# A change to a kernel

A Trainium2 kernel in Tile for eight cores. Each change is traced through the code before it is run; then its result is given, and at the end why.

## The inputs

From the reference program:

~~~python
kernel_name = 'mk_adaln_d1_jaxref_r4_f33fa8'
_drawn_inputs = setup_float32
def setup_float32(seed: int=0):
    np.random.seed(seed)
    _w = jnp.asarray
    def _L0_attn_setup():
        import jax, jax.numpy as jnp
        import numpy as np
        B, T, C, H = (4, 1024, 512, 16)
        Dh = C // H
        def _feature_map(x):
            return jax.nn.elu(x) + 1.0
        key = jax.random.key(0)
        ks = jax.random.split(key, 7)
        s = 0.02
        return {'x': jax.random.normal(ks[0], (B, T, C), dtype=jnp.float32), 'cos': jax.random.uniform(ks[1], (T, Dh), dtype=jnp.float32), 'sin': jax.random.uniform(ks[2], (T, Dh), dtype=jnp.float32), 'Wq': jax.random.normal(ks[3], (C, C), dtype=jnp.float32) * s, 'Wk': jax.random.normal(ks[4], (C, C), dtype=jnp.float32) * s, 'Wv': jax.random.normal(ks[5], (C, C), dtype=jnp.float32) * s, 'Wo': jax.random.normal(ks[6], (C, C), dtype=jnp.float32) * s}
    _L0_attn_in = _L0_attn_setup()
    def _L0_ffn_setup():
        import jax, jax.numpy as jnp
        import numpy as np
        IN_F, OUT_F = (512, 512)
        N_EXPERTS, RANK, TOP_K = (8, 128, 2)
        key = jax.random.key(0)
        k_x, k_r, k_a, k_b = jax.random.split(key, 4)
        hidden_states = jax.random.normal(k_x, (4, 1024, IN_F), dtype=jnp.float32)
        router_w = jax.random.normal(k_r, (IN_F, N_EXPERTS), dtype=jnp.float32) * IN_F ** (-0.5)
        Wa = jax.random.normal(k_a, (N_EXPERTS, IN_F, RANK), dtype=jnp.float32) * IN_F ** (-0.5)
        Wb = jax.random.normal(k_b, (N_EXPERTS, RANK, OUT_F), dtype=jnp.float32) * RANK ** (-0.5)
        return {'hidden_states': hidden_states, 'router_w': router_w, 'Wa': Wa, 'Wb': Wb}
    _L0_ffn_in = _L0_ffn_setup()
    _L0_c = _w((lambda *s: np.random.randn(*s).astype(np.float32) * 0.05)(2, 512))
    _L0_wmod = _w((lambda *s: np.random.randn(*s).astype(np.float32) * 0.05)(512, 6 * 512) * 512 ** (-0.5))
    _d = {'L0_attn_x': _L0_attn_in['x'], 'L0_attn_cos': _L0_attn_in['cos'], 'L0_attn_sin': _L0_attn_in['sin'], 'L0_attn_Wq': _L0_attn_in['Wq'], 'L0_attn_Wk': _L0_attn_in['Wk'], 'L0_attn_Wv': _L0_attn_in['Wv'], 'L0_attn_Wo': _L0_attn_in['Wo'], 'L0_ffn_router_w': _L0_ffn_in['router_w'], 'L0_ffn_Wa': _L0_ffn_in['Wa'], 'L0_ffn_Wb': _L0_ffn_in['Wb'], 'L0_c': _L0_c, 'L0_wmod': _L0_wmod}
    _x0 = _d['L0_attn_x']
    _d['L0_attn_x'] = jax.random.normal(jax.random.fold_in(jax.random.key(0), 1), (2, 1024, 512), dtype=_x0.dtype)
    del _x0
    return _d
def setup_float32(seed=0):
    import zlib
    import numpy as np
    out = dict(_drawn_inputs(seed))
    spreads = {}
    factors = {'L0_attn_Wq': 8.0, 'L0_attn_Wk': 8.0, 'L0_attn_Wv': 6.904, 'L0_attn_Wo': 7.57}
    for name, (base, spread) in spreads.items():
        noise = np.random.default_rng([zlib.crc32(name.encode()), seed]).standard_normal(out[name].shape)
        drawn = base * np.exp(spread * noise) if base else spread * noise
        out[name] = jnp.asarray(drawn.astype(out[name].dtype))
    for name, factor in factors.items():
        out[name] = (out[name] * factor).astype(out[name].dtype)
    return out
def setup_inputs():
    return {k: jnp.asarray(v).astype(jnp.bfloat16) for k, v in setup_float32(0).items()}
~~~

## The kernel

This version passes the check below.

~~~python
import numpy as np
from concourse import mybir, bass
from concourse.libnrt import PhysicalAddress, get_dma_mask_from_physical, logical_to_physical_core_id
F32 = mybir.dt.float32
BF = mybir.dt.bfloat16
ALU = mybir.AluOpType
ACT = mybir.ActivationFunctionType
NE = 8
def input_shard_spec():
    return {
        "L0_attn_x": ("core_a", ("core_b", "hbm"), None),
        "L0_wmod": (None, ("core_a", "core_b", "hbm")),
        "L0_attn_Wq": (("core_b", "hbm"), None),
        "L0_attn_Wk": (("core_b", "hbm"), None),
        "L0_attn_Wv": (("core_b", "hbm"), None),
        "L0_attn_Wo": (None, ("core_b", "hbm")),
        "L0_ffn_Wa": (("core_b", "hbm"), None, None),
        "L0_ffn_Wb": (("core_b", "hbm"), None, None),
    }
def _phys(arm, rank):
    base = arm.logical - arm.logical % 8
    return logical_to_physical_core_id((base + rank) % 128, arm.node_id_4, trn_type="TRN2")
def _engines(src, dst, free, n):
    ok = get_dma_mask_from_physical(src, dst) & free
    es = [e for e in range(16) if ok >> e & 1][:n]
    return sum(1 << e for e in es)
def kernel(tc, ins, outs):
    nc = tc.nc
    out = outs[0].rearrange("b t f -> (b t) f")
    pid = nc.sync.partition_id()
    from contextlib import ExitStack
    PE, DVE, AC, POOL, SP = (nc.tensor, nc.vector, nc.scalar, nc.gpsimd, nc.sync)
    with ExitStack() as st:
        sb = st.enter_context(tc.sbuf_pool(name="sb", bufs=1))
        wk = st.enter_context(tc.sbuf_pool(name="wk", bufs=2))
        pp = st.enter_context(tc.psum_pool(name="pp", bufs=6))
        px = st.enter_context(tc.psum_pool(name="px", bufs=1))
        E = mybir.EngineType
        def ps(shape, dt=F32):
            return pp.tile(shape, dt, name="ps", tag="ps")
        c2 = sb.tile([2, 512], BF, name="c2")
        xt = sb.tile([128, 2, 512], BF, name="xt")
        wm = sb.tile([128, 4, 384], BF, name="wm")
        Ws = {nm: sb.tile([128, 512], BF, name="Ws" + nm) for nm in "kvq"}
        Ws["o"] = sb.tile([128, 4, 128], BF, name="Wso")
        WTs = {nm: sb.tile([128, 512], BF, name="WTs" + nm) for nm in "kvqo"}
        WT = {nm: sb.tile([128, 4, 512], BF, name="WT" + nm) for nm in "kvqo"}
        rw = sb.tile([128, 4, 8], BF, name="rw")
        was = sb.tile([128, 2, 4, 128], BF, name="was")
        wbs = sb.tile([128, 2, 512], BF, name="wbs")
        wbgs = sb.tile([128, 2, 512], BF, name="wbgs")
        wa = sb.tile([128, 4, 2, 4, 128], BF, name="wa")
        wbg = sb.tile([128, 4, 2, 512], BF, name="wbg")
        mall = sb.tile([128, 24], F32, name="mall")
        kvall = sb.tile([128, 4, 132], BF, name="kvall")
        recv = [sb.tile([128, 7, 512], BF, name=f"recv{t}") for t in range(2)]
        x1 = [px.tile([128, 512], F32, name=f"x1{t}") for t in range(2)]
        st.enter_context(tc.manual_schedule(engines={E.PE, E.DVE, E.Activation, E.SP, E.Pool}))
        def load_w(nm):
            src = ins["L0_attn_W" + nm]
            return SP.dma_start(out=Ws[nm][:], in_=src.rearrange("(n p) f -> p n f", p=128) if nm == "o" else src[:, :])
        def after(inst, other):
            tc.add_manual_dep(inst.ins, other.ins.name, mybir.DependencyInfo(mybir.DependencyClass.Sync, mybir.DependencyReason.DATA), reason="dma order")
        SP.dma_start(out=c2[:], in_=ins["L0_c"][:, :])
        load_w("k")
        SP.dma_start(out=xt[:], in_=ins["L0_attn_x"][0].rearrange("(n p) f -> p n f", p=128))
        SP.dma_start(out=wm[:], in_=ins["L0_wmod"].rearrange("(n p) f -> p n f", p=128))
        for nm in "vq":
            load_w(nm)
        ident = sb.tile([128, 128], BF, name="ident")
        POOL.memset(ident[:], 0.0)
        POOL.affine_select(
            out=ident[:], in_=ident[:], compare_op=ALU.not_equal, fill=1.0, base=0,
            pattern=[[-1, 128]], channel_multiplier=1)
        warm = sb.tile([128, 1], F32, name="warm")
        DVE.memset(warm[:], 0.0)
        AC.activation(warm[:], warm[:], ACT.Exp)
        ones = sb.tile([128, 1], BF, name="ones")
        DVE.memset(ones[:], 1.0)
        mone = sb.tile([128, 1], F32, name="mone")
        DVE.memset(mone[:], -1.0)
        one1 = sb.tile([1, 512], BF, name="one1")
        DVE.memset(one1[:], 1.0)
        mhalf = sb.tile([128, 2], F32, name="mhalf")
        DVE.memset(mhalf[:], -0.5)
        epsr = sb.tile([2, 16], BF, name="epsr")
        eps_hi = 2.0 ** -20
        onesr = sb.tile([2, 128], BF, name="onesr")
        DVE.memset(onesr[:], 1.0)
        DVE.memset(epsr[:], float(1e-6 - eps_hi))
        DVE.memset(epsr[0:1, :], eps_hi)
        va = [sb.tile([128, 16, 33], BF, name=f"va{t}") for t in range(2)]
        for t in range(2):
            DVE.memset(va[t][:, :, 32:33], 1.0)
        hmask = sb.tile([128, 4], F32, name="hmask")
        DVE.memset(hmask[:], 0.0)
        for hb in range(4):
            DVE.memset(hmask[32 * hb:32 * hb + 32, hb:hb + 1], 1.0)
        bdn = [sb.tile([128, 2, 4, 32], BF, name=f"bdn{i}") for i in range(2)]
        bdd = sb.tile([128, 4, 4], BF, name="bdd")
        def warmup(n):
            for _ in range(n):
                PE.matmul(x1[1][:, 0:128], ident[:], ident[:], start=True, stop=True)
        def warmup2(n):
            if n:
                p = ps([128, 128])
                for _ in range(n):
                    PE.matmul(p[:], ident[:], ident[:], start=True, stop=True)
        cc = st.enter_context(tc.collective(
            replica_groups=[list(range(8))],
            shared_outs=[mall[:], kvall[:], recv[0][:], recv[1][:], wa[:], wbg[:]] + [WT[nm][:] for nm in "kvqo"], sems=12))
        s_mod, s_kv, s_wa, s_wb, *rest = cc.sems
        s_w = dict(zip("kvqo", rest[:4]))
        s_o = rest[4:]
        def share(arm, src, slot, sem):
            r = arm.logical % 8
            free = 0xFFFF
            transfers = []
            for q in range(4):
                dst = _phys(arm, r - r % 4 + q)
                pa = PhysicalAddress.from_phys(dst)
                m = _engines(arm.pa.phys, dst, free, 4)
                free &= ~m
                transfers.append(bass.RemoteDMATransfer(
                    dma_engine_mask=m, srcs=[src],
                    dsts=[bass.Dst(slot(r % 4), rid=arm.pa.rid, pnc=pa.pnc, write_sem=sem.sem)]))
            cc.remote_dma_fused(transfers)
        def wshare(arm, nm):
            share(arm, WTs[nm][:], lambda r: WT[nm][:, r, :], s_w[nm])
        def wtrans(nm, eng):
            pw = ps([128, 4, 128], BF)
            for n in range(4):
                src = Ws["o"][:, n, :] if nm == "o" else Ws[nm][:, n * 128:(n + 1) * 128]
                PE.transpose(pw[:, n, :], src, ident[:])
            dst = WTs[nm][:].rearrange("p (n f) -> p n f", n=4)
            if eng is DVE:
                DVE.tensor_copy(out=dst, in_=pw[:])
            else:
                return AC.copy(out=dst, in_=pw[:])
        def wrhs(nm, n):
            if nm == "o":
                return WT[nm][:, n, :]
            return WT[nm][:].rearrange("p r (n f) -> p r n f", n=4)[:, :, n, :]
        warmup(12)
        pc = ps([128, 4, 2], BF)
        for n in range(4):
            PE.transpose(pc[:, n, :], c2[:, n * 128:(n + 1) * 128], ident[:2, :2])
        warmup(3)
        cT = sb.tile([128, 4, 2], F32, name="cT")
        DVE.tensor_copy(out=cT[:], in_=pc[:])
        th = sb.tile([128, 4, 2], F32, name="th")
        AC.activation(th[:], cT[:], ACT.Exp, scale=-1.0)
        DVE.tensor_scalar(out=th[:], in0=th[:], scalar1=1.0, scalar2=None, op0=ALU.add)
        DVE.reciprocal(out=th[:], in_=th[:])
        sT = sb.tile([128, 4, 2], BF, name="sT")
        DVE.tensor_tensor(out=sT[:], in0=th[:], in1=cT[:], op=ALU.mult)
        wtrans("k", DVE)
        warmup(13)
        mv = sb.tile([128, 2, 2], F32, name="mv")
        rs1 = [sb.tile([128, 1], F32, name=f"rs1{t}") for t in range(2)]
        def ln1_stats(t):
            b6 = wk.tile([128, 6], F32, name="b6")
            DVE.bn_stats(out=b6[:], in_=xt[:, t, :])
            DVE.bn_aggr(out=mv[:, t, :], in_=b6[:])
        def ln1_rstd(t):
            POOL.tensor_scalar(out=rs1[t][:], in0=mv[:, t, 1:2], scalar1=1e-5, scalar2=None, op0=ALU.add)
            POOL.tensor_tensor(out=rs1[t][:], in0=rs1[t][:], in1=mhalf[:, 0:1], op=ALU.pow)
        ln1_stats(0)
        ln1_stats(1)
        pm = ps([128, 3, 2])
        for i in range(3):
            for n in range(4):
                PE.matmul(pm[:, i, :], wm[:, n, i * 128:(i + 1) * 128], sT[:, n, :], start=n == 0, stop=n == 3)
        mods = sb.tile([128, 2, 4, 3], F32, name="mods")
        DVE.tensor_copy(
            out=mods[:], in_=pm[:].rearrange("p i b -> p b i").unsqueeze(2).to_broadcast([128, 2, 4, 3]))
        wtrans("v", AC)
        qev = wtrans("q", AC)
        warmup(10)
        for arm in tc.SwitchCoreId([E.Pool]):
            wshare(arm, "k")
            ln1_rstd(0)
            inc = cc.remote_dma_broadcast_einops(
                mall[:], mods[:].rearrange("p b s i -> p (b s i)"), remote_sem=s_mod, rearrange="R p (S c) -> S p (R c)")
            ln1_rstd(1)
            wshare(arm, "v")
            wshare(arm, "q")
        after(load_w("o"), qev)
        SP.dma_start(out=wbs[:], in_=ins["L0_ffn_Wb"].rearrange("e r o -> r e o"))
        SP.dma_start(out=rw[:], in_=ins["L0_ffn_router_w"].rearrange("(n p) e -> p n e", p=128))
        for e in range(2):
            SP.dma_start(out=was[:, e], in_=ins["L0_ffn_Wa"][e].rearrange("(n p) r -> p n r", p=128))
        pt = [ps([128, 2, 256], BF) for _ in range(2)]
        def ln1_norm(t):
            xn = wk.tile([128, 512], BF, name="xn")
            DVE.tensor_scalar(out=xn[:], in0=xt[:, t, :], scalar1=mv[:, t, 0:1], scalar2=rs1[t][:], op0=ALU.subtract, op1=ALU.mult)
            for n in range(4):
                PE.transpose(pt[n % 2][:, n // 2, t * 128:(t + 1) * 128], xn[:, n * 128:(n + 1) * 128], ident[:])
        ln1_norm(0)
        ln1_norm(1)
        cc.wait_inc(s_mod, inc, acquire=[mall[:]])
        md = sb.tile([128, 24], F32, name="md")
        DVE.tensor_scalar(out=md[:, 4:8], in0=mall[:, 4:8], scalar1=1.0, scalar2=None, op0=ALU.add)
        hT = [sb.tile([128, 256], BF, name=f"hT{n}") for n in range(4)]
        for n in range(4):
            if n % 2 == 0:
                DVE.tensor_scalar(out=hT[n][:], in0=pt[0][:, n // 2, :], scalar1=md[:, 4 + n:5 + n], scalar2=mall[:, n:n + 1], op0=ALU.mult, op1=ALU.add)
            else:
                AC.activation(hT[n][:], pt[1][:, n // 2, :], ACT.Identity, scale=md[:, 4 + n:5 + n], bias=mall[:, n:n + 1])
        def elu1(dst, src, shape, nm):
            e = wk.tile(shape, BF, name="e" + nm)
            AC.activation(e[:], src, ACT.Exp, bias=mone[:])
            DVE.scalar_tensor_tensor(out=dst, in0=e[:], scalar=1.0, in1=src, op0=ALU.min, op1=ALU.max)
        kk = [sb.tile([128, 512], BF, name=f"kk{t}") for t in range(2)]
        def proj(nm, t):
            p = ps([128, 512])
            if nm == "k":
                PE.matmul(p[:], one1[:, 0:128], one1[:], start=True, stop=False)
            for n in range(4):
                PE.matmul(p[:], hT[n][:, t * 128:(t + 1) * 128], wrhs(nm, n), start=n == 0 and nm != "k", stop=n == 3)
            return p
        def kmul(t):
            for h in range(16):
                hb = h % 4
                PE.matmul(pkv[32 * hb:32 * hb + 32, h // 4, :], kk[t][:, h * 32:h * 32 + 32], va[t][:, h, :],
                          start=t == 0 and h < 4, stop=t == 1, tile_position=(0, 32 * hb), skip_group_check=True)
        def qproj(m2):
            pq = ps([128, 2, 256])
            for i in range(2):
                PE.matmul(pq[:, i, :], one1[:, 0:128], one1[:, 0:256], start=True, stop=False)
                m = m2 * 2 + i
                for n in range(4):
                    PE.matmul(pq[:, i, :], WT["q"][:, m, n * 128:(n + 1) * 128], hT[n][:], start=False, stop=n == 3)
            return pq
        def vcopy(t, pv):
            AC.copy(out=va[t][:, :, 0:32], in_=pv[:].rearrange("p (h e) -> p h e", e=32))
        cc.wait_inc(s_w["k"], 16, acquire=[WT["k"][:]])
        pk0 = proj("k", 0)
        elu1(kk[0][:], pk0[:], [128, 512], "k")
        pk1 = proj("k", 1)
        DVE.tensor_scalar(out=md[:, 16:20], in0=mall[:, 16:20], scalar1=1.0, scalar2=None, op0=ALU.add)
        g2 = mall[:].rearrange("p (a s) -> p a s", a=2)[:, :, 8:12]
        sg = sb.tile([128, 2, 4], F32, name="sg")
        ab = sb.tile([128, 2, 4], F32, name="ab")
        DVE.tensor_scalar(out=sg[:], in0=g2, scalar1=0.0, scalar2=2.0, op0=ALU.is_ge, op1=ALU.mult)
        DVE.tensor_scalar(out=sg[:], in0=sg[:], scalar1=-1.0, scalar2=None, op0=ALU.add)
        DVE.scalar_tensor_tensor(out=ab[:], in0=g2, scalar=-1.0, in1=g2, op0=ALU.mult, op1=ALU.max)
        DVE.scalar_tensor_tensor(out=md[:].rearrange("p (a s) -> p a s", a=2)[:, :, 8:12], in0=ab[:], scalar=0.25, in1=sg[:], op0=ALU.max, op1=ALU.mult)
        gbb = sb.tile([128, 4], BF, name="gbb")
        DVE.tensor_copy(out=gbb[:], in_=md[:, 20:24])
        elu1(kk[1][:], pk1[:], [128, 512], "k")
        cc.wait_inc(s_w["v"], 16, acquire=[WT["v"][:]])
        pv0 = proj("v", 0)
        vcopy(0, pv0)
        pv1 = proj("v", 1)
        vcopy(1, pv1)
        pkv = ps([128, 4, 33])
        kmul(0)
        qT = [sb.tile([128, 2, 256], BF, name=f"qT{i}") for i in range(2)]
        cc.wait_inc(s_w["q"], 16, acquire=[WT["q"][:]])
        pq0 = qproj(0)
        pg = ps([128, 512])
        for n in range(4):
            PE.matmul(pg[:, n * 128:(n + 1) * 128], gbb[:, n:n + 1].to_broadcast([128, 128]), ident[:], start=True, stop=True)
        kmul(1)
        for m in range(4):
            DVE.tensor_scalar(out=Ws["o"][:, m, :], in0=Ws["o"][:, m, :], scalar1=md[:, 8 + m:9 + m], scalar2=None, op0=ALU.mult)
        kvs = sb.tile([128, 132], BF, name="kvs")
        DVE.tensor_copy(out=kvs[:], in_=pkv[:].rearrange("p j e -> p (j e)"))
        wtrans("o", AC)
        gbc = sb.tile([128, 512], BF, name="gbc")
        AC.copy(out=gbc[:], in_=pg[:])
        for e in range(2):
            DVE.tensor_tensor(out=wbgs[:, e, :], in0=wbs[:, e, :], in1=gbc[:], op=ALU.mult)
        for arm in tc.SwitchCoreId([E.Pool]):
            share(arm, kvs[:], lambda r: kvall[:, r, :], s_kv)
            wshare(arm, "o")
            share(arm, was[:], lambda r: wa[:, r], s_wa)
            share(arm, wbgs[:], lambda r: wbg[:, r], s_wb)
        elu1(qT[0][:], pq0[:], [128, 2, 256], "q")
        pq1 = qproj(1)
        elu1(qT[1][:], pq1[:], [128, 2, 256], "q")
        cc.wait_inc(s_kv, 16, acquire=[kvall[:]])
        pks = ps([128, 4, 33])
        for r in range(4):
            PE.matmul(pks[:].rearrange("p j e -> p (j e)"), ident[:], kvall[:, r, :], start=r == 0, stop=r == 3)
        DVE.tensor_tensor(out=bdd[:], in0=pks[:, :, 32:33].to_broadcast([128, 4, 4]),
                          in1=hmask[:].unsqueeze(1).to_broadcast([128, 4, 4]), op=ALU.mult)
        for i in range(2):
            DVE.tensor_tensor(out=bdn[i][:], in0=pks[:, 2 * i:2 * i + 2, 0:32].unsqueeze(2).to_broadcast([128, 2, 4, 32]),
                              in1=hmask[:].unsqueeze(1).unsqueeze(3).to_broadcast([128, 2, 4, 32]), op=ALU.mult)
        S = [dict(), dict()]
        def attn_pe(t):
            s = S[t]
            ts = slice(t * 128, (t + 1) * 128)
            s["den"] = ps([128, 16])
            s["num"] = ps([128, 4, 4, 32])
            for j in range(4):
                PE.matmul(s["den"][:, 4 * j:4 * j + 4], onesr[:], epsr[:, 0:4], start=True, stop=False)
                PE.matmul(s["den"][:, 4 * j:4 * j + 4], qT[j // 2][:, j % 2, ts], bdd[:, j, :], start=False, stop=True)
            for j in range(4):
                PE.matmul(s["num"][:, j, :, :].rearrange("p a b -> p (a b)"), qT[j // 2][:, j % 2, ts], bdn[j // 2][:, j % 2, :, :].rearrange("p a b -> p (a b)"), start=True, stop=True)
        def attn_dve(t):
            s = S[t]
            rz = wk.tile([128, 16], F32, name="rz")
            DVE.reciprocal(out=rz[:], in_=s["den"][:])
            s["att"] = []
            for h in range(2):
                a = wk.tile([128, 2, 128], BF, name=f"att{h}")
                DVE.tensor_tensor(out=a[:].rearrange("p j (a b) -> p j a b", b=32), in0=s["num"][:, 2 * h:2 * h + 2, :, :],
                                  in1=rz[:, 8 * h:8 * h + 8].rearrange("p (j a) -> p j a", a=4).unsqueeze(3).to_broadcast([128, 2, 4, 32]), op=ALU.mult)
                s["att"].append(a)
        def attn_tr(t):
            s = S[t]
            s["attT"] = []
            for h in range(2):
                p = ps([128, 2, 128], BF)
                for i in range(2):
                    PE.transpose(p[:, i, :], s["att"][h][:, i, :], ident[:])
                a = wk.tile([128, 2, 128], BF, name=f"attT{h}")
                if h == 0:
                    AC.copy(out=a[:], in_=p[:])
                else:
                    DVE.tensor_copy(out=a[:], in_=p[:])
                s["attT"].append(a)
        def wo_pe(t):
            s = S[t]
            PE.matmul(x1[t][:], ident[:], xt[:, t, :], start=True, stop=False)
            for n in range(4):
                PE.matmul(x1[t][:], s["attT"][n // 2][:, n % 2, :], wrhs("o", n), start=False, stop=n == 3)
        def ln2_stats(t):
            s = S[t]
            b6 = wk.tile([128, 6], F32, name="b6b")
            DVE.bn_stats(out=b6[:], in_=x1[t][:])
            s["mv"] = wk.tile([128, 2], F32, name="mvb")
            DVE.bn_aggr(out=s["mv"][:], in_=b6[:])
        def ln2_center(t):
            s = S[t]
            s["xc"] = wk.tile([128, 512], BF, name="xc")
            AC.activation(s["xc"][:], x1[t][:], ACT.Identity, scale=-1.0, bias=s["mv"][:, 0:1])
        def ln2_rstd(t):
            s = S[t]
            s["rs"] = wk.tile([128, 1], F32, name="rs2")
            POOL.tensor_scalar(out=s["rs"][:], in0=s["mv"][:, 1:2], scalar1=1e-5, scalar2=None, op0=ALU.add)
            POOL.tensor_tensor(out=s["rs"][:], in0=s["rs"][:], in1=mhalf[:, 0:1], op=ALU.pow)
        def ln2_norm(t):
            s = S[t]
            dg = wk.tile([128, 128], BF, name="dg")
            DVE.tensor_scalar(out=dg[:], in0=ident[:], scalar1=s["rs"][:], scalar2=-1.0, op0=ALU.mult, op1=ALU.mult)
            s["pt2"] = [ps([128, 2, 128]) for _ in range(2)]
            for n in range(4):
                PE.matmul(s["pt2"][n // 2][:, n % 2, :], s["xc"][:, n * 128:(n + 1) * 128], dg[:], start=True, stop=True)
        def h2_evac(t):
            s = S[t]
            s["h2"] = [wk.tile([128, 2, 128], BF, name=f"h2{h}") for h in range(2)]
            for n in (0, 2, 1, 3):
                if n < 2:
                    DVE.tensor_scalar(out=s["h2"][0][:, n, :], in0=s["pt2"][0][:, n, :], scalar1=md[:, 16 + n:17 + n], scalar2=mall[:, 12 + n:13 + n], op0=ALU.mult, op1=ALU.add)
                else:
                    AC.activation(s["h2"][1][:, n - 2, :], s["pt2"][1][:, n - 2, :], ACT.Identity, scale=md[:, 16 + n:17 + n], bias=mall[:, 12 + n:13 + n])
        def router_pe(t):
            s = S[t]
            s["pr"] = ps([128, 136])
            for n in range(4):
                PE.matmul(s["pr"][:, 0:8], s["h2"][n // 2][:, n % 2, :], rw[:, n, :], start=n == 0, stop=n == 3)
            for n in range(4):
                PE.matmul(s["pr"][:, 8:136], s["h2"][n // 2][:, n % 2, :], s["h2"][n // 2][:, n % 2, :], start=n == 0, stop=n == 3)
        def ha_pe(t, g):
            s = S[t]
            p = ps([128, 4, 128])
            for i in range(4):
                e = g * 4 + i
                for n in range(4):
                    PE.matmul(p[:, i, :], wa[:, e // 2, e % 2, n, :], s["h2"][n // 2][:, n % 2, :], start=n == 0, stop=n == 3)
            s.setdefault("pha", []).append(p)
            s.setdefault("ha", [])
        def ha_evac(t, g):
            s = S[t]
            h = wk.tile([128, 4, 128], BF, name=f"ha{g}")
            AC.copy(out=h[:], in_=s["pha"][g][:])
            s["ha"].append(h)
        def router_a(t):
            s = S[t]
            s["ss"] = wk.tile([128, 1], F32, name="ss")
            dgm = wk.tile([128, 128], F32, name="dgm")
            DVE.scalar_tensor_tensor(out=dgm[:], in0=s["pr"][:, 8:136], scalar=1.0, in1=ident[:], op0=ALU.mult, op1=ALU.mult, accum_out=s["ss"][:])
            DVE.tensor_scalar(out=s["ss"][:], in0=s["ss"][:], scalar1=1e-24, scalar2=None, op0=ALU.max)
            s["rn"] = wk.tile([128, 1], F32, name="rn")
            POOL.tensor_tensor(out=s["rn"][:], in0=s["ss"][:], in1=mhalf[:, 0:1], op=ALU.pow)
            s["m8"] = wk.tile([128, 8], F32, name="m8")
            DVE.max(out=s["m8"][:], in_=s["pr"][:, 0:8])
            s["df"] = wk.tile([128, 8], F32, name="df")
            DVE.tensor_scalar(out=s["df"][:], in0=s["pr"][:, 0:8], scalar1=s["m8"][:, 0:1], scalar2=None, op0=ALU.subtract)
        def router_b(t):
            s = S[t]
            s["ex"] = wk.tile([128, 8], F32, name="ex")
            AC.activation(s["ex"][:], s["df"][:], ACT.Exp, scale=s["rn"][:])
        def router_c(t):
            s = S[t]
            wgt = wk.tile([128, 8], F32, name="wgt")
            sm = wk.tile([128, 1], F32, name="sm")
            DVE.scalar_tensor_tensor(out=wgt[:], in0=s["pr"][:, 0:8], scalar=s["m8"][:, 1:2], in1=s["ex"][:], op0=ALU.is_ge, op1=ALU.mult, accum_out=sm[:])
            rsm = wk.tile([128, 1], F32, name="rsm")
            DVE.reciprocal(out=rsm[:], in_=sm[:])
            s["comb"] = wk.tile([128, 8], BF, name="comb")
            DVE.tensor_scalar(out=s["comb"][:], in0=wgt[:], scalar1=rsm[:], scalar2=None, op0=ALU.mult)
        def comb_pe(t):
            s = S[t]
            s["pcb"] = []
            for g in range(2):
                p = ps([128, 4, 128])
                for i in range(4):
                    e = g * 4 + i
                    PE.matmul(p[:, i, :], s["comb"][:, e:e + 1].to_broadcast([128, 128]), ident[:], start=True, stop=True)
                s["pcb"].append(p)
        def gt_dve(t):
            s = S[t]
            s["gT"] = []
            for g in range(2):
                gT = wk.tile([128, 4, 128], BF, name=f"gT{g}")
                DVE.tensor_tensor(out=gT[:], in0=s["pcb"][g][:], in1=s["ha"][g][:], op=ALU.mult)
                s["gT"].append(gT)
        def wb_pe(t):
            s = S[t]
            for e in range(8):
                PE.matmul(x1[t][:], s["gT"][e // 4][:, e % 4, :], wbg[:, e // 2, e % 2, :], start=False, stop=e == 7, skip_group_check=True)
        o = [sb.tile([128, 512], BF, name=f"o{t}") for t in range(2)]
        def o_evac(t):
            AC.copy(out=o[t][:], in_=x1[t][:])
        def send(t):
            near, far = s_o[2 * t:2 * t + 2]
            for arm in tc.SwitchCoreId([E.Pool]):
                r = arm.logical % 8
                if r == 0:
                    cc.wait_inc(near, 3 * 16, acquire=[recv[t][:, 0:3, :]])
                    cc.wait_inc(far, 4 * 8, acquire=[recv[t][:, 3:7, :]])
                else:
                    dst = _phys(arm, 0)
                    m = _engines(arm.pa.phys, dst, 0xFFFF, 16)
                    cc.remote_dma(recv[t][:, r - 1, :], o[t][:], remote_sem=near if r < 4 else far, pid=PhysicalAddress.from_phys(dst).pnc,
                                  routing_id=arm.pa.rid, dma_engine_mask=m)
            on = out.rearrange("(r n p) f -> n p r f", n=2, p=128)[t]
            SP.dma_start(out=on[:, 0, :], in_=o[t][:], cond=pid == 0, cond_hint=True)
            SP.dma_start(out=on[:, 1:4, :], in_=recv[t][:, 0:3, :], cond=pid == 0, cond_hint=True)
            SP.dma_start(out=on[:, 4:8, :], in_=recv[t][:, 3:7, :], cond=pid == 0, cond_hint=True)
        cc.wait_inc(s_w["o"], 16, acquire=[WT["o"][:]])
        cc.wait_inc(s_wa, 16, acquire=[wa[:]])
        cc.wait_inc(s_wb, 16, acquire=[wbg[:]])
        attn_pe(0)
        attn_pe(1)
        attn_dve(0)
        attn_tr(0)
        attn_dve(1)
        wo_pe(0)
        attn_tr(1)
        wo_pe(1)
        ln2_stats(0)
        ln2_rstd(0)
        ln2_center(0)
        warmup2(8)
        ln2_norm(0)
        ln2_stats(1)
        ln2_rstd(1)
        h2_evac(0)
        ln2_center(1)
        router_pe(0)
        ha_pe(0, 0)
        ln2_norm(1)
        ha_pe(0, 1)
        router_a(0)
        h2_evac(1)
        ha_evac(0, 0)
        router_b(0)
        router_pe(1)
        router_c(0)
        ha_evac(0, 1)
        comb_pe(0)
        ha_pe(1, 0)
        router_a(1)
        gt_dve(0)
        router_b(1)
        ha_evac(1, 0)
        ha_pe(1, 1)
        wb_pe(0)
        router_c(1)
        ha_evac(1, 1)
        o_evac(0)
        send(0)
        comb_pe(1)
        gt_dve(1)
        wb_pe(1)
        o_evac(1)
        send(1)
~~~

## The check

Each version is built for the chip and then run in the instruction-level simulator with its race detector on. The run must end, and the outputs must be finite and agree with the reference within bounds. A version can fail by a data race, a semaphore race, a deadlock, NaN or inf, wrong values, a read of memory that it has not written, or a refusal by the build. The simulator fills memory that was never written with NaN and refuses most reads of bytes that still belong to an earlier tile. Tile gives a tile its slot at its first write; tiles of one tag take their slots in the order in which the code first writes them, while other ready work may be reordered; a deadlock over slots is found when the kernel is built. The race detector takes semaphore waits and drains, with what follows from them, as order. Queue order serves between TensorE's matmuls and transposes, except in the row-tile case below; on another engine it does not order a compute instruction's write after an earlier compute instruction's read, whatever the distance. It also counts as data races, when nothing orders them, two engines on one PSUM bank and 32-partition quadrant, reads included; two matmuls from different row tiles of one tiling mode into one bank and quadrant; and two Pool instructions in which different Q7 cores both read or both write the same 16 partitions, the cores being counted from each operand's start partition. A wait on an engine's compute instruction covers its earlier compute instructions. Most reads of SBUF or PSUM bytes last written under another tensor's name are refused, padding included.

## Change 1, to the kernel above

~~~diff
--- before.py
+++ after.py
@@ -53,7 +53,7 @@
         wbg = sb.tile([128, 4, 2, 512], BF, name="wbg")
         mall = sb.tile([128, 24], F32, name="mall")
         kvall = sb.tile([128, 4, 132], BF, name="kvall")
-        recv = [sb.tile([128, 7, 512], BF, name=f"recv{t}") for t in range(2)]
+        recv = [sb.tile([128, 8, 512], BF, name="recv0")] + [sb.tile([128, 8, 256], BF, name=f"recv1{h}") for h in range(2)]
         x1 = [px.tile([128, 512], F32, name=f"x1{t}") for t in range(2)]
         st.enter_context(tc.manual_schedule(engines={E.PE, E.DVE, E.Activation, E.SP, E.Pool}))
         def load_w(nm):
@@ -62,8 +62,8 @@
         def after(inst, other):
             tc.add_manual_dep(inst.ins, other.ins.name, mybir.DependencyInfo(mybir.DependencyClass.Sync, mybir.DependencyReason.DATA), reason="dma order")
         SP.dma_start(out=c2[:], in_=ins["L0_c"][:, :])
+        SP.dma_start(out=xt[:], in_=ins["L0_attn_x"][0].rearrange("(n p) f -> p n f", p=128))
         load_w("k")
-        SP.dma_start(out=xt[:], in_=ins["L0_attn_x"][0].rearrange("(n p) f -> p n f", p=128))
         SP.dma_start(out=wm[:], in_=ins["L0_wmod"].rearrange("(n p) f -> p n f", p=128))
         for nm in "vq":
             load_w(nm)
@@ -108,7 +108,7 @@
                     PE.matmul(p[:], ident[:], ident[:], start=True, stop=True)
         cc = st.enter_context(tc.collective(
             replica_groups=[list(range(8))],
-            shared_outs=[mall[:], kvall[:], recv[0][:], recv[1][:], wa[:], wbg[:]] + [WT[nm][:] for nm in "kvqo"], sems=12))
+            shared_outs=[mall[:], kvall[:], recv[0][:], recv[1][:], recv[2][:], wa[:], wbg[:]] + [WT[nm][:] for nm in "kvqo"], sems=14))
         s_mod, s_kv, s_wa, s_wb, *rest = cc.sems
         s_w = dict(zip("kvqo", rest[:4]))
         s_o = rest[4:]
@@ -154,8 +154,9 @@
         DVE.reciprocal(out=th[:], in_=th[:])
         sT = sb.tile([128, 4, 2], BF, name="sT")
         DVE.tensor_tensor(out=sT[:], in0=th[:], in1=cT[:], op=ALU.mult)
-        wtrans("k", DVE)
-        warmup(13)
+        warmup(6)
+        wtrans("k", AC)
+        warmup(6)
         mv = sb.tile([128, 2, 2], F32, name="mv")
         rs1 = [sb.tile([128, 1], F32, name=f"rs1{t}") for t in range(2)]
         def ln1_stats(t):
@@ -178,11 +179,11 @@
         qev = wtrans("q", AC)
         warmup(10)
         for arm in tc.SwitchCoreId([E.Pool]):
+            ln1_rstd(0)
             wshare(arm, "k")
-            ln1_rstd(0)
+            ln1_rstd(1)
             inc = cc.remote_dma_broadcast_einops(
                 mall[:], mods[:].rearrange("p b s i -> p (b s i)"), remote_sem=s_mod, rearrange="R p (S c) -> S p (R c)")
-            ln1_rstd(1)
             wshare(arm, "v")
             wshare(arm, "q")
         after(load_w("o"), qev)
@@ -224,14 +225,11 @@
                 hb = h % 4
                 PE.matmul(pkv[32 * hb:32 * hb + 32, h // 4, :], kk[t][:, h * 32:h * 32 + 32], va[t][:, h, :],
                           start=t == 0 and h < 4, stop=t == 1, tile_position=(0, 32 * hb), skip_group_check=True)
-        def qproj(m2):
-            pq = ps([128, 2, 256])
-            for i in range(2):
-                PE.matmul(pq[:, i, :], one1[:, 0:128], one1[:, 0:256], start=True, stop=False)
-                m = m2 * 2 + i
-                for n in range(4):
-                    PE.matmul(pq[:, i, :], WT["q"][:, m, n * 128:(n + 1) * 128], hT[n][:], start=False, stop=n == 3)
-            return pq
+        def qproj(pq, m2, i):
+            PE.matmul(pq[:, i, :], one1[:, 0:128], one1[:, 0:256], start=True, stop=False)
+            m = m2 * 2 + i
+            for n in range(4):
+                PE.matmul(pq[:, i, :], WT["q"][:, m, n * 128:(n + 1) * 128], hT[n][:], start=False, stop=n == 3)
         def vcopy(t, pv):
             AC.copy(out=va[t][:, :, 0:32], in_=pv[:].rearrange("p (h e) -> p h e", e=32))
         cc.wait_inc(s_w["k"], 16, acquire=[WT["k"][:]])
@@ -258,15 +256,18 @@
         kmul(0)
         qT = [sb.tile([128, 2, 256], BF, name=f"qT{i}") for i in range(2)]
         cc.wait_inc(s_w["q"], 16, acquire=[WT["q"][:]])
-        pq0 = qproj(0)
-        pg = ps([128, 512])
-        for n in range(4):
-            PE.matmul(pg[:, n * 128:(n + 1) * 128], gbb[:, n:n + 1].to_broadcast([128, 128]), ident[:], start=True, stop=True)
+        pq0 = ps([128, 2, 256])
+        qproj(pq0, 0, 0)
         kmul(1)
         for m in range(4):
             DVE.tensor_scalar(out=Ws["o"][:, m, :], in0=Ws["o"][:, m, :], scalar1=md[:, 8 + m:9 + m], scalar2=None, op0=ALU.mult)
         kvs = sb.tile([128, 132], BF, name="kvs")
         DVE.tensor_copy(out=kvs[:], in_=pkv[:].rearrange("p j e -> p (j e)"))
+        qproj(pq0, 0, 1)
+        elu1(qT[0][:], pq0[:], [128, 2, 256], "q")
+        pg = ps([128, 512])
+        for n in range(4):
+            PE.matmul(pg[:, n * 128:(n + 1) * 128], gbb[:, n:n + 1].to_broadcast([128, 128]), ident[:], start=True, stop=True)
         wtrans("o", AC)
         gbc = sb.tile([128, 512], BF, name="gbc")
         AC.copy(out=gbc[:], in_=pg[:])
@@ -277,9 +278,13 @@
             wshare(arm, "o")
             share(arm, was[:], lambda r: wa[:, r], s_wa)
             share(arm, wbgs[:], lambda r: wbg[:, r], s_wb)
-        elu1(qT[0][:], pq0[:], [128, 2, 256], "q")
-        pq1 = qproj(1)
+        pq1 = ps([128, 2, 256])
+        qproj(pq1, 1, 0)
+        qproj(pq1, 1, 1)
         elu1(qT[1][:], pq1[:], [128, 2, 256], "q")
+        for t in range(2):
+            PE.matmul(x1[t][:], ident[:], xt[:, t, :], start=True, stop=False)
+        warmup2(3)
         cc.wait_inc(s_kv, 16, acquire=[kvall[:]])
         pks = ps([128, 4, 33])
         for r in range(4):
@@ -289,6 +294,7 @@
         for i in range(2):
             DVE.tensor_tensor(out=bdn[i][:], in0=pks[:, 2 * i:2 * i + 2, 0:32].unsqueeze(2).to_broadcast([128, 2, 4, 32]),
                               in1=hmask[:].unsqueeze(1).unsqueeze(3).to_broadcast([128, 2, 4, 32]), op=ALU.mult)
+        warmup2(12)
         S = [dict(), dict()]
         def attn_pe(t):
             s = S[t]
@@ -325,9 +331,8 @@
                 s["attT"].append(a)
         def wo_pe(t):
             s = S[t]
-            PE.matmul(x1[t][:], ident[:], xt[:, t, :], start=True, stop=False)
-            for n in range(4):
-                PE.matmul(x1[t][:], s["attT"][n // 2][:, n % 2, :], wrhs("o", n), start=False, stop=n == 3)
+            for n in range(4):
+                PE.matmul(x1[t][:], s["attT"][n // 2][:, n % 2, :], wrhs("o", n), start=False, stop=n == 3, skip_group_check=True)
         def ln2_stats(t):
             s = S[t]
             b6 = wk.tile([128, 6], F32, name="b6b")
@@ -350,14 +355,12 @@
             s["pt2"] = [ps([128, 2, 128]) for _ in range(2)]
             for n in range(4):
                 PE.matmul(s["pt2"][n // 2][:, n % 2, :], s["xc"][:, n * 128:(n + 1) * 128], dg[:], start=True, stop=True)
-        def h2_evac(t):
-            s = S[t]
-            s["h2"] = [wk.tile([128, 2, 128], BF, name=f"h2{h}") for h in range(2)]
-            for n in (0, 2, 1, 3):
-                if n < 2:
-                    DVE.tensor_scalar(out=s["h2"][0][:, n, :], in0=s["pt2"][0][:, n, :], scalar1=md[:, 16 + n:17 + n], scalar2=mall[:, 12 + n:13 + n], op0=ALU.mult, op1=ALU.add)
-                else:
-                    AC.activation(s["h2"][1][:, n - 2, :], s["pt2"][1][:, n - 2, :], ACT.Identity, scale=md[:, 16 + n:17 + n], bias=mall[:, 12 + n:13 + n])
+        def h2_evac(t, i):
+            s = S[t]
+            if i == 0:
+                s["h2"] = [wk.tile([128, 2, 128], BF, name=f"h2{h}") for h in range(2)]
+            DVE.tensor_scalar(out=s["h2"][0][:, i, :], in0=s["pt2"][0][:, i, :], scalar1=md[:, 16 + i:17 + i], scalar2=mall[:, 12 + i:13 + i], op0=ALU.mult, op1=ALU.add)
+            AC.activation(s["h2"][1][:, i, :], s["pt2"][1][:, i, :], ACT.Identity, scale=md[:, 18 + i:19 + i], bias=mall[:, 14 + i:15 + i])
         def router_pe(t):
             s = S[t]
             s["pr"] = ps([128, 136])
@@ -420,32 +423,35 @@
                 gT = wk.tile([128, 4, 128], BF, name=f"gT{g}")
                 DVE.tensor_tensor(out=gT[:], in0=s["pcb"][g][:], in1=s["ha"][g][:], op=ALU.mult)
                 s["gT"].append(gT)
-        def wb_pe(t):
+        def wb_pe(t, cols):
             s = S[t]
             for e in range(8):
-                PE.matmul(x1[t][:], s["gT"][e // 4][:, e % 4, :], wbg[:, e // 2, e % 2, :], start=False, stop=e == 7, skip_group_check=True)
-        o = [sb.tile([128, 512], BF, name=f"o{t}") for t in range(2)]
-        def o_evac(t):
-            AC.copy(out=o[t][:], in_=x1[t][:])
-        def send(t):
-            near, far = s_o[2 * t:2 * t + 2]
+                PE.matmul(x1[t][:, cols], s["gT"][e // 4][:, e % 4, :], wbg[:, e // 2, e % 2, cols], start=False, stop=e == 7, skip_group_check=True)
+        pieces = [(0, slice(0, 512)), (1, slice(0, 256)), (1, slice(256, 512))]
+        def o_evac(i, eng):
+            t, cols = pieces[i]
+            if eng is AC:
+                AC.copy(out=recv[i][:, 0, :], in_=x1[t][:, cols])
+            else:
+                DVE.tensor_copy(out=recv[i][:, 0, :], in_=x1[t][:, cols])
+        def send(ps_):
             for arm in tc.SwitchCoreId([E.Pool]):
                 r = arm.logical % 8
-                if r == 0:
-                    cc.wait_inc(near, 3 * 16, acquire=[recv[t][:, 0:3, :]])
-                    cc.wait_inc(far, 4 * 8, acquire=[recv[t][:, 3:7, :]])
-                else:
-                    dst = _phys(arm, 0)
-                    m = _engines(arm.pa.phys, dst, 0xFFFF, 16)
-                    cc.remote_dma(recv[t][:, r - 1, :], o[t][:], remote_sem=near if r < 4 else far, pid=PhysicalAddress.from_phys(dst).pnc,
-                                  routing_id=arm.pa.rid, dma_engine_mask=m)
-            on = out.rearrange("(r n p) f -> n p r f", n=2, p=128)[t]
-            SP.dma_start(out=on[:, 0, :], in_=o[t][:], cond=pid == 0, cond_hint=True)
-            SP.dma_start(out=on[:, 1:4, :], in_=recv[t][:, 0:3, :], cond=pid == 0, cond_hint=True)
-            SP.dma_start(out=on[:, 4:8, :], in_=recv[t][:, 3:7, :], cond=pid == 0, cond_hint=True)
-        cc.wait_inc(s_w["o"], 16, acquire=[WT["o"][:]])
-        cc.wait_inc(s_wa, 16, acquire=[wa[:]])
-        cc.wait_inc(s_wb, 16, acquire=[wbg[:]])
+                for i in ps_:
+                    near, far = s_o[2 * i:2 * i + 2]
+                    if r == 0:
+                        cc.wait_inc(near, 3 * 16, acquire=[recv[i][:, 1:4, :]])
+                        cc.wait_inc(far, 4 * 8, acquire=[recv[i][:, 4:8, :]])
+                    else:
+                        dst = _phys(arm, 0)
+                        m = _engines(arm.pa.phys, dst, 0xFFFF, 16)
+                        cc.remote_dma(recv[i][:, r, :], recv[i][:, 0, :], remote_sem=near if r < 4 else far, pid=PhysicalAddress.from_phys(dst).pnc,
+                                      routing_id=arm.pa.rid, dma_engine_mask=m)
+            for i in ps_:
+                t, cols = pieces[i]
+                on = out.rearrange("(r n p) f -> n p r f", n=2, p=128)[t]
+                for sl in (slice(0, 4), slice(4, 8)):
+                    SP.dma_start(out=on[:, sl, cols], in_=recv[i][:, sl, :], cond=pid == 0, cond_hint=True)
         attn_pe(0)
         attn_pe(1)
         attn_dve(0)
@@ -461,33 +467,37 @@
         ln2_norm(0)
         ln2_stats(1)
         ln2_rstd(1)
-        h2_evac(0)
+        h2_evac(0, 0)
+        h2_evac(0, 1)
         ln2_center(1)
         router_pe(0)
         ha_pe(0, 0)
         ln2_norm(1)
+        router_a(0)
+        router_b(0)
+        ha_evac(0, 0)
         ha_pe(0, 1)
-        router_a(0)
-        h2_evac(1)
-        ha_evac(0, 0)
-        router_b(0)
-        router_pe(1)
+        h2_evac(1, 0)
         router_c(0)
+        h2_evac(1, 1)
         ha_evac(0, 1)
         comb_pe(0)
+        router_pe(1)
+        gt_dve(0)
         ha_pe(1, 0)
         router_a(1)
-        gt_dve(0)
         router_b(1)
         ha_evac(1, 0)
+        router_c(1)
+        comb_pe(1)
+        wb_pe(0, slice(0, 512))
         ha_pe(1, 1)
-        wb_pe(0)
-        router_c(1)
         ha_evac(1, 1)
-        o_evac(0)
-        send(0)
-        comb_pe(1)
+        o_evac(0, AC)
+        send([0])
         gt_dve(1)
-        wb_pe(1)
-        o_evac(1)
-        send(1)
+        wb_pe(1, slice(0, 256))
+        o_evac(1, AC)
+        wb_pe(1, slice(256, 512))
+        o_evac(2, DVE)
+        send([1, 2])
~~~

### Trace

1. The hunks in order.
- `recv` becomes three tiles of 8 slots: [128,8,512] and two of [128,8,256].
- The `xt` load moves ahead of `load_w("k")`.
- `shared_outs` gains `recv[2]`, and sems goes from 12 to 14.
- `wtrans("k")` moves to AC between two `warmup(6)` calls.
- Both `ln1_rstd` calls move within the Pool arm.
- `qproj` is split by `i`. `pg` and the `elu1` of `qT[0]` move.
- The x1 opening matmuls (`ident` by `xt`) move ahead of the s_kv wait. `warmup2(3)` and `warmup2(12)` are added.
- `wo_pe` loses its opening matmul and gains `skip_group_check`.
- `h2_evac` takes `i`.
- `wb_pe` takes `cols`, `o_evac` writes `recv[i][:, 0, :]`, and `send` takes a list.
- The three `cc.wait_inc` lines on `s_w["o"]`, `s_wa` and `s_wb` are deleted.
- The tail calls are reordered.

2. Semaphore count. `s_mod, s_kv, s_wa, s_wb, *rest` over 14 leaves 10. `rest[:4]` goes to kvqo, so `s_o` has 6. `s_o[2*i:2*i+2]` for i = 0, 1, 2 gives pairs (0,1), (2,3), (4,5). No pair is shared, so this closes.

3. Final gather. Rank r writes `recv[i][:, r, :]` on core 0: rank 1 slot 1, rank 4 slot 4, rank 7 slot 7. Core 0 waits for 3*16 on near with slots 1:4 and 4*8 on far with slots 4:8. Three ranks and four ranks match those totals, and the per-transfer amounts are those of the old code. Slot 0 is written only locally, by `o_evac`. The SP stores of slots 0:4 and 4:8 cover all eight. Does a remote write land on a core's own source slot? Remote destinations lie on core 0 at r >= 1, so it does not.

4. Could x1[1] suffer a bank conflict? `o_evac(1, AC)` reads columns 0:256 while `wb_pe(1, slice(256, 512))` writes the same 2 KiB bank, and then DVE reads columns 256:512. All three are accesses of one tile, and Tile serialises a same-bank pair of two engines within a tensor. AC read, PE write, DVE read therefore form a chain. Closed.

5. x1 accumulation. The opening matmul has `start=True, stop=False`. `wo_pe` adds with `start=False`, then `wb_pe` adds per column half with `start=False`. The Trainium skill says the first flag clears the written-bits of the whole bank and that later matmuls add where the bit is set. Earlier `warmup` writes to x1[1] are on the same engine and come before the opening, so the opening overwrites them. Matmuls in between go to other banks (ps tiles). The values hold.

6. pp slots in the tail, six buffers. First writes: warm tile, pt2(0) twice, pr0, pha00, pt2(1)a fill six. pt2(1)b takes the warm tile's slot. pha01 needs pt2(0)a, released by `h2_evac(0, ·)`, which is earlier. The comb(0) pair needs pt2(0)b and pr0, and pr0 is last read by `router_c(0)`, which stands before `comb_pe(0)`. pr1 takes pha00, evacuated earlier. pha10 takes pt2(1)a, read by `h2_evac(1, ·)` earlier. The comb(1) pair takes pt2(1)b and pha01, both already evacuated. pha11 takes the first comb(0) slot, read by `gt_dve(0)` earlier. No wait cycle appears.

7. The front. `wtrans("k", AC)` copies PSUM to SBUF on ScalarE, which is legal, and `WTs["k"]` is sent by Pool later. `ln1_rstd(0)` reads `mv`, which `ln1_stats` has written earlier in the code. `qproj(pq0, 0, 0)` and `(pq0, 0, 1)` open separate groups in one bank; the second start clears bits, but the first half's group is finished, so its data stay. `elu1` of pq0 comes after both.

8. The deleted waits. Old lines: `cc.wait_inc(s_w["o"], 16, acquire=[WT["o"][:]])`, `cc.wait_inc(s_wa, 16, acquire=[wa[:]])`, `cc.wait_inc(s_wb, 16, acquire=[wbg[:]])`. Do they reappear among the added lines? The added `wait_inc` lines name only `near` and `far`. The unchanged ones name s_mod, `s_w["k"]`, `s_w["v"]`, `s_w["q"]` and s_kv. The gap between the last two hunks is nine old lines against nine new ones, so nothing is inserted there. No wait on these three semaphores remains.

9. Who writes those bytes? `WT["o"]` is filled only by `wshare(arm, "o")`, `wa` by `share(arm, was[:], ...)` and `wbg` by `share(arm, wbgs[:], ...)`. In each, the four cores of a group each write slot r % 4. The core's own slot also goes through the remote DMA (q runs over all four), so there is no local write. Readers: `wo_pe(0)` takes `wrhs("o", n)`, all n; `ha_pe` takes `wa[:, e // 2, ...]`, e 0 to 7; `wb_pe` takes `wbg[:, e // 2, ...]`.

10. Does another wait order these? The s_kv wait of 16 covers four writers' `kvs` transfers. They are issued before `wshare(arm, "o")` on Pool, so the s_kv value says nothing about later transfers. The Trainium skill states that DMA ordering comes only from the completion semaphore, and that queue position does not order two DMAs. Three of the four writers are also other cores, whose issue times this core's PE never observes. Nothing orders `wo_pe(0)`'s read of `WT["o"]` after the remote writes; `wa` and `wbg` are in the same state.

11. Forecast. Steps 2 to 4, 6 and 7 close, and step 5 does so for the values. Steps 8 to 10 leave remote writes into `WT["o"]`, `wa` and `wbg` unordered with TensorE reads on every schedule. The first met is `wo_pe(0)` on `WT["o"]`. If the data arrived late the reads would also meet unwritten bytes, but that depends on timing, whereas the missing order is certain. A data race is the expected first report.

Verdict before the run: it fails with a data race (chance of passing: 3 in 100).

### Result

The version failed with a data race.

~~~text
concourse.bass_interp.WorkerRaceCondition: Worker process crashed during simulation: 1 (exit code 1), 2 (exit code 1), 3 (exit code 1), 5 (exit code 1), 6 (exit code 1), 7 (exit code 1), 8 (exit code 1)
Worker 1 raised bass_rust.RaceCondition: Multi-core race on WTo_122: prior op issued by core 0, current op issued by core 0 (detected on core 0)
READ(WTo_122) without proper synchronization with prior op WRITE(WTo_122) that updates collective_7_88 to 4, but this READ only waited on collective_7_88 >= 0.
Prior Instruction I-4532 :  PL RemoteDMAHostgenTriggerAnt wait:S[Activation_88]>=13 out=[dt.bfloat16@WTo_122_set:[[2048, 128], [1, 512]], dt.bfloat16@WTo_122_set:[[2048, 128], [1, 512]], dt.bfloat16@WTo_122_set:[[2048, 128], [1, 512]], dt.bfloat16@WTo_122_set:[[2048, 128], [1, 512]]] in=[dt.bfloat16@WTso_118_set:[[512, 128], [1, 512]], dt.bfloat16@WTso_118_set:[[512, 128], [1, 512]], dt.bfloat16@WTso_118_set:[[512, 128], [1, 512]], dt.bfloat16@WTso_118_set:[[512, 128], [1, 512]]] local_sem_update=SyncUpdate(sync_type='semaphore', id=127, ant_name='DMAHOSTGEN2_88', update_mode='sem-add-imm', up [cut]
Current Instruction I-6655 :  PE Matmult out=[dt.float32@x10_134_set:[[512, 128], [1, 512]]] in=[dt.bfloat16@WTo_122_set:[[2048, 128], [1, 512]], dt.bfloat16@attT0_6642_set:[[256, 128], [1, 128]]] start_tensor_calc=False stop_tensor_calc=False tile_size=(128, 128) tile_position=(0, 0) ldweights=False  layer=timed_kernel
Prior Instruction Traceback:
File "kernel.py", line 278, in kernel
wshare(arm, "o")
File "kernel.py", line 129, in wshare
share(arm, WTs[nm][:], lambda r: WT[nm][:, r, :], s_w[nm])
~~~

## Why change 1 failed

Another version passed the same check. Against the failing version:

~~~diff
--- before.py
+++ after.py
@@ -283,7 +283,7 @@
         qproj(pq1, 1, 1)
         elu1(qT[1][:], pq1[:], [128, 2, 256], "q")
         for t in range(2):
-            PE.matmul(x1[t][:], ident[:], xt[:, t, :], start=True, stop=False)
+            PE.matmul(x1[t][:], ident[:], xt[:, t, :], start=True, stop=True)
         warmup2(3)
         cc.wait_inc(s_kv, 16, acquire=[kvall[:]])
         pks = ps([128, 4, 33])
@@ -452,6 +452,9 @@
                 on = out.rearrange("(r n p) f -> n p r f", n=2, p=128)[t]
                 for sl in (slice(0, 4), slice(4, 8)):
                     SP.dma_start(out=on[:, sl, cols], in_=recv[i][:, sl, :], cond=pid == 0, cond_hint=True)
+        cc.wait_inc(s_w["o"], 16, acquire=[WT["o"][:]])
+        cc.wait_inc(s_wa, 16, acquire=[wa[:]])
+        cc.wait_inc(s_wb, 16, acquire=[wbg[:]])
         attn_pe(0)
         attn_pe(1)
         attn_dve(0)
~~~

The change deletes the three lines `cc.wait_inc(s_w["o"], 16, acquire=[WT["o"][:]])`, `cc.wait_inc(s_wa, 16, acquire=[wa[:]])` and `cc.wait_inc(s_wb, 16, acquire=[wbg[:]])`, and no added line names those semaphores. Such a call executes nothing itself: it makes this core's later reads and writes of the acquired buffer wait for the count. `wshare(arm, "o")` still fills `WT["o"]` by remote DMA, each of four cores writing its slot.

In the message I-4532 is core 0's own send, which raises the semaphore to 4, a quarter of the 16. I-6655 is a matmul into x10 with `attT0` as an input, so the first `wo_pe(0)` read. It "only waited on collective_7_88 >= 0", that is, on nothing. The s_kv count covers only the earlier `kvs` transfers.

The deciding rule is in the Trainium skill's DMA page: data are known to have landed only when the full semaphore count has arrived, and no queue order replaces that. The three restored lines remove the fault, for `wa` and `wbg` too; in the first kernel the same lines protected these reads. The passing version differs in one more line, `stop=False` turned into `stop=True` on the opening matmul into `x1[t]`. That flag orders no read of `WT["o"]` after a remote write, so it cannot have removed this race.

On a chip the harm is real: the code lets TensorE read `WT["o"]`, `wa` and `wbg` before the peers' data have landed, and the result would be stale. How often that happens is not run.

The trace in hindsight. No step that the forecast rests on is false. Step 5 is loose in one phrase: `wb_pe` adds per column half only on x1[1], while `wb_pe(0, slice(0, 512))` adds to x1[0] at full width. Steps 8 to 10 decided it: the deleted waits, the sole remote writers, and the finding that s_kv covers only the earlier transfer. Step 11 named the first read met, `wo_pe(0)` on `WT["o"]`, and the message shows that pair. The recounts agree: 14 semaphores leave 10, four for the weights and six for `s_o`; the gap between the last two hunks is nine lines on both sides; the update to 4 times four writers makes 16. The same gap for `wa` and `wbg`, named in steps 9 and 10, is absent from the passing version. Its pass supports the closings of steps 2 to 4, 6 and 7 in the simulator, the slot walk among them. It supports step 5 only with `stop=True` on the opening matmul; the `stop=False` that the step closed over is not tested by any run shown.

To carry over. When a change rewrites a block next to `cc.wait_inc` lines, list every buffer that remote transfers fill and check that a wait with `acquire=` for that buffer still stands before its first read.
